# Vertex-degree weighting moved earlier, onto its own row buffer, with Activation and Vector reordering in the x2 and x3 phases

A Trainium2 kernel in raw Bass, reviewed for correctness before it was run.

## The reference

~~~python
import numpy as np
import jax
import jax.numpy as jnp
def _softmax(x, axis=-1):
    return jax.nn.softmax(x, axis=axis)
def _gelu(x):
    return jax.nn.gelu(x, approximate=True)
def _silu(x):
    return jax.nn.silu(x)
def _sigmoid(x):
    return jax.nn.sigmoid(x)
def _layernorm(x, axis=-1, eps=1e-05):
    m = jnp.mean(x, axis=axis, keepdims=True)
    v = jnp.var(x, axis=axis, keepdims=True)
    return (x - m) / jnp.sqrt(v + eps)
def _scatter_add(tgt, idx, src, axis=0):
    return tgt.at[idx].add(src)
def _segment_sum(src, seg, n):
    return jax.ops.segment_sum(src, seg, n)
kernel_name = 'mk_adj_resnorm_d4_adj_r2_2dee63'
def setup_inputs(seed: int=0):
    np.random.seed(seed)
    _w = jnp.asarray
    def _rec_inputs():
        import jax
        import jax.numpy as jnp
        _gk = jax.random.key(seed)
        x = -0.0003929 + 0.9999 * jax.random.normal(jax.random.fold_in(_gk, 1), (8, 1024, 256), jnp.float32)
        _a = jax.random.bernoulli(jax.random.fold_in(_gk, 2), 0.0078125, (8, 1024, 1024))
        _a = jnp.logical_or(_a, jnp.eye(1024, dtype=bool))
        _af = _a.astype(jnp.float32)
        _af = _af * jax.random.uniform(jax.random.fold_in(_gk, 3), (8, 1024, 1024), jnp.float32, 0.05, 1)
        adj = _af
        return (x, adj)
    x, adj = _rec_inputs()
    def _L0_gnn_setup():
        import jax, jax.numpy as jnp
        import numpy as np
        EPS = 1e-06
        key = jax.random.key(seed)
        k1, k2, k3 = jax.random.split(key, 3)
        B, N, F, O = (8, 2048, 256, 256)
        x = jax.random.normal(k1, (B, N, F), dtype=jnp.float32)
        adj = jax.random.uniform(k2, (B, N, N), dtype=jnp.float32)
        W = jax.random.normal(k3, (O, 2 * F), dtype=jnp.float32) * (1.0 / np.sqrt(2 * F))
        return {'x': x, 'adj': adj, 'W': W}
    _L0_gnn_all = _L0_gnn_setup()
    _L0_gnn_in = {k: v for k, v in _L0_gnn_all.items() if k in ('W',)}
    del _L0_gnn_all
    def _L1_gnn_setup():
        import jax, jax.numpy as jnp
        import numpy as np
        N = 4096
        F = 256
        C = 256
        key = jax.random.key(seed)
        k1, k2, k3 = jax.random.split(key, 3)
        X = jax.random.normal(k1, (1, N, F), dtype=jnp.float32)
        A = jax.random.uniform(k2, (1, N, N), dtype=jnp.float32)
        kernel = jax.random.normal(k3, (F, C), dtype=jnp.float32) * (1.0 / np.sqrt(F))
        bias = jnp.zeros((C,), dtype=jnp.float32)
        return {'X': X, 'A': A, 'kernel': kernel, 'bias': bias}
    _L1_gnn_all = _L1_gnn_setup()
    _L1_gnn_in = {k: v for k, v in _L1_gnn_all.items() if k in ('kernel', 'bias')}
    del _L1_gnn_all
    def _L2_gnn_setup():
        import jax, jax.numpy as jnp
        import numpy as np
        EPS_LN = 1e-05
        def hypergraph_conv(x, adj, W, b):
            N, C, _ = adj.shape
            H = (adj != 0).astype(x.dtype)
            w = adj.reshape(N, -1)[:, :C]
            xw = jnp.einsum('ncd,hd->nch', x, W)
            Dn = jnp.einsum('nce,ne->nc', H, w)
            Dn = jnp.where(Dn > 0, 1.0 / Dn, 0.0)
            Be = H.sum(axis=1)
            Be = jnp.where(Be > 0, 1.0 / Be, 0.0)
            m = Be[:, :, None] * jnp.einsum('nce,nch->neh', H, xw)
            out = Dn[:, :, None] * jnp.einsum('nce,neh->nch', H, m)
            return out + b
        def layer_norm(x, g, b):
            mu = jnp.mean(x, axis=-1, keepdims=True)
            var = jnp.var(x, axis=-1, keepdims=True)
            return (x - mu) * jax.lax.rsqrt(var + EPS_LN) * g + b
        key = jax.random.key(seed)
        ks = jax.random.split(key, 4)
        N, C, Din, Dh, Dout = (16, 512, 256, 512, 256)
        x = jax.random.normal(ks[0], (N, C, Din), dtype=jnp.float32)
        adj = jax.random.uniform(ks[1], (N, C, C), dtype=jnp.float32, minval=0.1, maxval=1.0)
        W1 = jax.random.normal(ks[2], (Dh, Din), dtype=jnp.float32) * (1.0 / np.sqrt(Din))
        b1 = jnp.zeros((Dh,), dtype=jnp.float32)
        gamma = jnp.ones((Dh,), dtype=jnp.float32)
        beta = jnp.zeros((Dh,), dtype=jnp.float32)
        W2 = jax.random.normal(ks[3], (Dout, Dh), dtype=jnp.float32) * (1.0 / np.sqrt(Dh))
        b2 = jnp.zeros((Dout,), dtype=jnp.float32)
        return {'x': x, 'adj': adj, 'W1': W1, 'b1': b1, 'gamma': gamma, 'beta': beta, 'W2': W2, 'b2': b2}
    _L2_gnn_all = _L2_gnn_setup()
    _L2_gnn_in = {k: v for k, v in _L2_gnn_all.items() if k in ('W1', 'b1', 'gamma', 'beta', 'W2', 'b2')}
    del _L2_gnn_all
    def _L3_gnn_setup():
        import jax, jax.numpy as jnp
        import numpy as np
        B, N, F_IN, F_HID, F_OUT = (32, 512, 256, 256, 256)
        def _gcn_layer(x, adj, W, b):
            support = jnp.einsum('bnf,fh->bnh', x, W)
            return jnp.einsum('bnm,bmh->bnh', adj, support) + b
        key = jax.random.key(seed)
        ks = jax.random.split(key, 8)
        def xavier(k, fan_in, fan_out):
            bound = float(np.sqrt(6.0 / (fan_in + fan_out)))
            return jax.random.uniform(k, (fan_in, fan_out), jnp.float32, -bound, bound)
        return {'batch_graph': jax.random.normal(ks[0], (B, N, F_IN), jnp.float32), 'adj': jax.random.uniform(ks[1], (B, N, N), jnp.float32), 'W1': xavier(ks[2], F_IN, F_HID), 'b1': jnp.zeros((F_HID,), jnp.float32), 'W2': xavier(ks[3], F_HID, F_HID), 'b2': jnp.zeros((F_HID,), jnp.float32), 'W3': xavier(ks[4], F_HID, F_OUT), 'b3': jnp.zeros((F_OUT,), jnp.float32)}
    _L3_gnn_all = _L3_gnn_setup()
    _L3_gnn_in = {k: v for k, v in _L3_gnn_all.items() if k in ('W1', 'b1', 'W2', 'b2', 'W3', 'b3')}
    del _L3_gnn_all
    return {'x': x, 'adj': adj, 'L0_gnn_W': _L0_gnn_in['W'], 'L1_gnn_kernel': _L1_gnn_in['kernel'], 'L1_gnn_bias': _L1_gnn_in['bias'], 'L2_gnn_W1': _L2_gnn_in['W1'], 'L2_gnn_b1': _L2_gnn_in['b1'], 'L2_gnn_gamma': _L2_gnn_in['gamma'], 'L2_gnn_beta': _L2_gnn_in['beta'], 'L2_gnn_W2': _L2_gnn_in['W2'], 'L2_gnn_b2': _L2_gnn_in['b2'], 'L3_gnn_W1': _L3_gnn_in['W1'], 'L3_gnn_b1': _L3_gnn_in['b1'], 'L3_gnn_W2': _L3_gnn_in['W2'], 'L3_gnn_b2': _L3_gnn_in['b2'], 'L3_gnn_W3': _L3_gnn_in['W3'], 'L3_gnn_b3': _L3_gnn_in['b3']}
def reference(x, adj, L0_gnn_W, L1_gnn_kernel, L1_gnn_bias, L2_gnn_W1, L2_gnn_b1, L2_gnn_gamma, L2_gnn_beta, L2_gnn_W2, L2_gnn_b2, L3_gnn_W1, L3_gnn_b1, L3_gnn_W2, L3_gnn_b2, L3_gnn_W3, L3_gnn_b3):
    import jax
    import jax.numpy as jnp
    def _L0_gnn_ref(x, adj, W):
        import jax, jax.numpy as jnp
        import numpy as np
        EPS = 1e-06
        deg = jnp.sum(adj, axis=-1, keepdims=True)
        agg = jnp.einsum('bij,bjf->bif', adj, x) / jnp.maximum(deg, EPS)
        cat = jnp.concatenate([x, agg], axis=2)
        out = jnp.einsum('bnf,of->bno', cat, W)
        return jax.nn.relu(out)
    def _L1_gnn_ref(X, A, kernel, bias):
        import jax, jax.numpy as jnp
        import numpy as np
        N = 4096
        F = 256
        C = 256
        Ah = A + jnp.eye(A.shape[-1], dtype=A.dtype)[None, :, :]
        dh = jax.lax.rsqrt(jnp.sum(Ah, axis=-1))
        An = dh[:, :, None] * Ah * dh[:, None, :]
        out = jnp.einsum('bnm,bmf,fc->bnc', An, X, kernel) + bias
        return jax.nn.relu(out)
    def _L2_gnn_ref(x, adj, W1, b1, gamma, beta, W2, b2):
        import jax, jax.numpy as jnp
        import numpy as np
        EPS_LN = 1e-05
        def hypergraph_conv(x, adj, W, b):
            N, C, _ = adj.shape
            H = (adj != 0).astype(x.dtype)
            w = adj.reshape(N, -1)[:, :C]
            xw = jnp.einsum('ncd,hd->nch', x, W)
            Dn = jnp.einsum('nce,ne->nc', H, w)
            Dn = jnp.where(Dn > 0, 1.0 / Dn, 0.0)
            Be = H.sum(axis=1)
            Be = jnp.where(Be > 0, 1.0 / Be, 0.0)
            m = Be[:, :, None] * jnp.einsum('nce,nch->neh', H, xw)
            out = Dn[:, :, None] * jnp.einsum('nce,neh->nch', H, m)
            return out + b
        def layer_norm(x, g, b):
            mu = jnp.mean(x, axis=-1, keepdims=True)
            var = jnp.var(x, axis=-1, keepdims=True)
            return (x - mu) * jax.lax.rsqrt(var + EPS_LN) * g + b
        h = jax.nn.relu(hypergraph_conv(x, adj, W1, b1))
        h = layer_norm(h, gamma, beta)
        y = hypergraph_conv(h, adj, W2, b2)
        return y + x
    def _L3_gnn_ref(batch_graph, adj, W1, b1, W2, b2, W3, b3):
        import jax, jax.numpy as jnp
        import numpy as np
        B, N, F_IN, F_HID, F_OUT = (32, 512, 256, 256, 256)
        def _gcn_layer(x, adj, W, b):
            support = jnp.einsum('bnf,fh->bnh', x, W)
            return jnp.einsum('bnm,bmh->bnh', adj, support) + b
        x = jax.nn.relu(_gcn_layer(batch_graph, adj, W1, b1))
        x = jax.nn.relu(_gcn_layer(x, adj, W2, b2))
        out = _gcn_layer(x, adj, W3, b3)
        return out
    x = _layernorm(x + _L0_gnn_ref(x, adj, L0_gnn_W), axis=-1)
    x = _layernorm(x + _L1_gnn_ref(x, adj, L1_gnn_kernel, L1_gnn_bias), axis=-1)
    x = _layernorm(x + _L2_gnn_ref(x, adj, L2_gnn_W1, L2_gnn_b1, L2_gnn_gamma, L2_gnn_beta, L2_gnn_W2, L2_gnn_b2), axis=-1)
    x = _layernorm(x + _L3_gnn_ref(x, adj, L3_gnn_W1, L3_gnn_b1, L3_gnn_W2, L3_gnn_b2, L3_gnn_W3, L3_gnn_b3), axis=-1)
    return x
_drawn_inputs = setup_inputs
def setup_inputs(seed=0):
    import zlib
    import numpy as np
    out = dict(_drawn_inputs(seed))
    spreads = {'L1_gnn_bias': (0.0, 0.1),
     'L2_gnn_b1': (0.0, 0.1),
     'L2_gnn_gamma': (1.0, 0.2),
     'L2_gnn_beta': (0.0, 0.283),
     'L2_gnn_b2': (0.0, 0.1),
     'L3_gnn_b1': (0.0, 0.1),
     'L3_gnn_b2': (0.0, 0.369),
     'L3_gnn_b3': (0.0, 0.635)}
    factors = {}
    for name, (base, spread) in spreads.items():
        noise = np.random.default_rng([zlib.crc32(name.encode()), seed]).standard_normal(out[name].shape)
        drawn = base * np.exp(spread * noise) if base else spread * noise
        out[name] = jnp.asarray(drawn.astype(out[name].dtype))
    for name, factor in factors.items():
        out[name] = (out[name] * factor).astype(out[name].dtype)
    return out
~~~

## The kernel before

This version passed the check below.

Parts that the change does not touch are left out, as marked.

~~~python
from contextlib import ExitStack
import concourse.bass as bass
from concourse import mybir
ALU = mybir.AluOpType
ACT = mybir.ActivationFunctionType
F32 = mybir.dt.float32
F32R = mybir.dt.float32r
P = 128
B = 8
N = 1024
F = 256
HID = 512
NT = N // P
FC = F // P
HC = HID // P
HALF = N // 2
SLOTS = 4
HT_SLOTS = 3
WCH = 10
W_L0, W_L1, W_L2A, W_L2B, W_L3 = 0, 2, 3, 5, 7
CHUNKS = 4 + 2 * NT + 2 * NT
T_LAG, Y_LAG = 3, 4
STEPS = NT + Y_LAG
WEIGHED_EARLY = 5
EPS_LN = 1e-5
EPS_DEG = 1e-6
PAIRS = range(NT // 2)
ADJ = [(h, m) for h in range(2) for m in range(NT)]
NAT = [(n, e) for n in range(NT) for e in range(2)]
class Signal:
    def __init__(self, sem, labels, before=0):
        self.sem, self.labels, self.before, self.said = sem, list(labels), before, 0
    def at(self, label, b):
        return b * len(self.labels) + (self.before + self.labels.index(label) + 1)
    def one(self, label):
        assert self.labels[self.said % len(self.labels)] == label, (label, self.labels[self.said % len(self.labels)])
        self.said += 1
        return 1
class Steps:
    def __init__(self, per_graph):
        self.per_graph, self.n = per_graph, 0
    def one(self):
        self.n += 1
        return 1
    def now(self, b):
        return b * self.per_graph + self.n
def job_labels():
# ... lines 48 to 119 left out
NORMS = [("x1", (0, 1, 2, 3)), ("x1", (4, 5)), ("x1", (6, 7))]
# ... lines 121 to 123 left out
def build(nc, x, xT, adj, adjT, weights, rows, cols, eye, out):
    ctx = ExitStack()
    with ctx:
        def sb(name, cols_, dt=F32):
            return ctx.enter_context(nc.sbuf_tensor(name, [P, cols_], dt))
        def sem(name):
            return ctx.enter_context(nc.semaphore(name))
        A_hi = sb("A_hi", NT * N, F32R)
        A_lo = sb("A_lo", NT * N, F32R)
        with nc.sbuf_tensor("y0", [P, NT * F], F32) as y0:
            pass
        slab = sb("slab", NT * N, F32R)
        stage = sb("stage", SLOTS * HALF)
        ht = sb("ht", HT_SLOTS * HALF, F32R)
        W_hi = sb("W_hi", WCH * HALF, F32R)
        W_lo = sb("W_lo", WCH * HALF, F32R)
        P_hi = sb("P_hi", NT * F, F32R)
        P_lo = sb("P_lo", NT * F, F32R)
        Q_hi = sb("Q_hi", NT * F, F32R)
        Q_lo = sb("Q_lo", NT * F, F32R)
        xres = sb("xres", NT * F)
        colsum = sb("colsum", N)
        ytmp = sb("ytmp", 4 * F)
        eye_r = sb("eye_r", 3 * P, F32R)
        rows_sb = sb("rows_sb", 5 * F)
        betaW = sb("betaW", F)
# ... lines 150 to 163 left out
        bank = [ctx.enter_context(nc.psum_tensor("bank%d" % i, [P, HALF], F32)) for i in range(8)]
# ... lines 165 to 224 left out
        def psum(label):
            return bank[place[label]]
        def apart(eng):
            eng.nop(nofuse=True)
        def adj_chunk(t, h, m):
            return t[:, N * m + HALF * h:N * m + HALF * (h + 1)]
        def fmajor(t, h, f):
            return t[:, 4 * F * h:4 * F * (h + 1)].rearrange("p (t f c) -> p t f c", t=4, f=FC)[:, :, f, :]
        def quad(ap):
# ... lines 234 to 247 left out
        def _(sp):
            sp.dma_start(cols_sb[:], cols).then_inc(const_in, 16)
            sp.dma_start(ytmp[:, 0:3 * P], eye).then_inc(const_in, 16)
            sp.dma_start(rows_sb[:], rows).then_inc(const_in, 16)
            for i in range(WCH):
# ... lines 253 to 271 left out
            def load_adj(b, n, e):
                j = J_NAT(n, e)
                if j < 4 + 2 * NT + SLOTS:
                    before = ADJ[j - 8]
                    sp.wait_ge(adj_split.sem, adj_split.at(before, b))
                    sp.wait_ge(adj_summed.sem, adj_summed.at(before, b))
                else:
                    sp.wait_ge(h_made.sem, h_made.at(NAT[j - 8 - 2 * NT], b))
                apart(sp)
                sp.dma_start(slot(slot_of(j)), adj[b, P * n:P * (n + 1), HALF * e:HALF * (e + 1)]).then_inc(stage_full[slot_of(j)], 16)
            def graph(b, last):
                for m in range(NT):
                    load_adjT(b, 1, m)
                for n, e in NAT:
                    load_adj(b, n, e)
                sp.wait_ge(psum_read.sem, psum_read.at(("cnt",), b))
                apart(sp)
                sp.dma_start(colsum[:], adj[b, 0:1, :].broadcast_to([P, N])).then_inc(w_in, 16)
                if not last:
                    sp.wait_ge(bank_done.sem, bank_done.at(("hT", NT - 1), b))
                    load_xT(b + 1)
                    for m in range(NT):
                        load_adjT(b + 1, 0, m)
                for g in PAIRS:
                    sp.wait_ge(norm_ready.sem, norm_ready.at(("x4", (2 * g, 2 * g + 1)), b))
                    apart(sp)
                    sp.dma_start(out[b, 2 * P * g:2 * P * (g + 1), :].rearrange("(t p) c -> p t c", p=P),
                                 xres[:, 2 * F * g:2 * F * (g + 1)].rearrange("p (t c) -> p t c", t=2)).then_inc(stored, 16)
                if not last:
                    sp.wait_ge(stored, (b + 1) * (16 * 4))
# ... lines 302 to 314 left out
        def _(pe):
            def product(o, stat, mov, start, stop, signal=None):
                passes = [(s, v) for i, s in enumerate(stat) for k, v in enumerate(mov) if i + k < 2]
                for i, (s, v) in enumerate(passes):
# ... lines 319 to 366 left out
            def graph(b, last):
# ... lines 368 to 379 left out
                for h in range(2):
# ... lines 381 to 386 left out
                    for m, tiles in [(m, range(4)) for m in range(NT)] if h == 0 else [(m, (i,)) for i in range(4) for m in range(NT)]:
                        if h == 0 and m % 2 == 0:
                            pe.wait_ge(split_ready.sem, split_ready.at(("S0", m // 2), b))
                        if tiles[0] == 0:
                            pe.wait_ge(adj_split.sem, adj_split.at((h, m), b))
# ... lines 392 to 454 left out
                for s in range(STEPS):
# ... lines 456 to 463 left out
                    if 0 <= t < NT:
                        label = ("hT", t)
                        open_bank(label, b)
                        pe.wait_ge(norm_ready.sem, norm_ready.at(("h", (t,)), b))
                        for j in range(HC):
                            mm = nc.tensor.transpose(psum(label)[:, P * j:P * (j + 1)], slot(t % SLOTS)[:, P * j:P * (j + 1)], eye_r[:, P:2 * P].bitcast(F32))
# ... lines 470 to 533 left out
                    pe.wait_ge(beta_made, HC)
                for j in range(2):
                    mm = nc.tensor.matmul(bank[0][:, 0:F], ytmp[:, P * (2 * i + j):P * (2 * i + j + 1)], slot((W_L2B + i) % SLOTS)[:, F * j:F * (j + 1)],
                                          start=(i == 0 and j == 0), stop=(i == 1 and j == 1))
                mm.then_inc(beta_done, 1)
            pe.wait_ge(last_read.sem, 1)
            pe.wait_ge(w_split, WCH)
            with pe.Fori(0, B - 1) as b:
                graph(b, False)
            graph(B - 1, True)
        @block.scalar
        def _(act):
            def hi(label, dst, src, b, scale=1.0):
                nc.scalar.activation(dst, src, ACT.Identity if not isinstance(scale, float) else ACT.Copy, scale=scale).then_inc(hi_ready.sem, hi_ready.one(label))
            def hi_job(label, dst, b):
                act.wait_ge(bank_done.sem, bank_done.at(label, b))
                hi(label, dst, psum(label)[:] if len(label) == 2 else quad(psum(label)[:]), b)
            def refill(b, h, m):
                act.wait_ge(stage_full[slot_of(J_ADJ(h, m))], landed(J_ADJ(h, m), b))
                nc.scalar.copy(adj_chunk(A_hi, h, m), slot(slot_of(J_ADJ(h, m)))).then_inc(adj_hi.sem, adj_hi.one((h, m)))
            def split_xT(b, q):
                act.wait_ge(stage_full[slot_of(J_XT(q))], landed(J_XT(q), b))
                nc.scalar.copy(Q_hi[:, q * HALF:(q + 1) * HALF], slot(slot_of(J_XT(q)))).then_inc(xt_hi.sem, xt_hi.one(q))
            def root(norm, b):
                act.wait_ge(var_ready.sem, var_ready.at(norm, b))
                i = stat_slot(norm)
                v = mv[:, 2 * i:2 * (i + len(norm[1]))].rearrange("p (t k) -> p t k", k=2)[:, :, 1]
                nc.scalar.activation(std[:, i:i + len(norm[1])], v, ACT.Sqrt, bias=eps[:]).then_inc(std_ready.sem, std_ready.one(norm))
            def graph(b, last):
                for g in PAIRS:
                    hi_job(("S0", g), P_hi[:, 2 * F * g:2 * F * (g + 1)], b)
                def copy_xw(g):
                    act.wait_ge(bank_done.sem, bank_done.at(("XW", g), b))
                    nc.scalar.copy(y0[:, 2 * F * g:2 * F * (g + 1)], psum(("XW", g))[:]).then_inc(xw_copied.sem, xw_copied.one(g))
                def root_degrees(h):
                    act.wait_ge(deg_ready.sem, deg_ready.at(h, b))
                    nc.scalar.activation(dh[:, 4 * h:4 * h + 4], deg[:, 4 * h:4 * h + 4], ACT.Sqrt, bias=ones[:]).then_inc(sqdeg_ready.sem, sqdeg_ready.one(h))
                def x1_hi(norm):
                    act.wait_ge(dh_ready.sem, dh_ready.at(norm[1][0] // 4, b))
                    act.wait_ge(norm_ready.sem, norm_ready.at(norm, b))
                    for t in norm[1]:
                        hi(("x1", t), Q_hi[:, F * t:F * (t + 1)], xres[:, F * t:F * (t + 1)], b, dh[:, t:t + 1])
# ... lines 576 to 586 left out
                root(NORMS[2], b)
                x1_hi(NORMS[1])
                x1_hi(NORMS[2])
                def x2(g):
                    norm = ("x2", (2 * g, 2 * g + 1))
                    act.wait_ge(norm_ready.sem, norm_ready.at(norm, b))
                    for t in norm[1]:
                        hi(("x2", t), P_hi[:, F * t:F * (t + 1)], xres[:, F * t:F * (t + 1)], b)
                for label in (("U", 0, 0), ("U", 0, 1), ("U", 1, 0)):
                    hi_job(label, fmajor(P_hi, label[1], label[2]), b)
                root(("x2", (0, 1)), b)
                hi_job(("U", 1, 1), fmajor(P_hi, 1, 1), b)
                for g in PAIRS:
                    if g + 1 in PAIRS:
                        root(("x2", (2 * g + 2, 2 * g + 3)), b)
                    x2(g)
                def edges(kind):
                    for e in range(NT):
                        if kind == "T" and e == 0:
                            act.wait_ge(be_ready.sem, be_ready.at(0, b))
                        act.wait_ge(bank_done.sem, bank_done.at((kind, e // 2), b))
                        hi((kind, e), Q_hi[:, F * e:F * (e + 1)], psum((kind, e // 2))[:, F * (e % 2):F * (e % 2 + 1)], b, be[:, e:e + 1])
                edges("T")
                for h in range(2):
                    for f in range(FC):
                        hi_job(("Z", h, f), fmajor(P_hi, h, f), b)
                for s in range(STEPS):
                    t = s - T_LAG
                    if 0 <= t < NT:
                        hi_job(("hT", t), Q_hi[:, HALF * (t % SLOTS):HALF * (t % SLOTS + 1)], b)
                    if s < NT:
                        act.wait_ge(psum_read.sem, psum_read.at(("h", s), b))
                        nc.scalar.activation(slot(s % SLOTS), slot(s % SLOTS), ACT.Relu).then_inc(relu_ready.sem, relu_ready.one(("h", s)))
                    if 1 <= s <= NT:
                        root(("h", (s - 1,)), b)
                    if 0 <= s - Y_LAG < NT and (s - Y_LAG) % 2:
                        g = (s - Y_LAG) // 2
                        act.wait_ge(psum_read.sem, psum_read.at(("y", g), b))
                        hi(("y", g), P_hi[:, 2 * F * g:2 * F * (g + 1)], ytmp[:, 2 * F * (g % 2):2 * F * (g % 2 + 1)], b)
                edges("T2")
                def x3T(g):
                    hi_job(("x3T", g), R_hi[:, 2 * F * g:2 * F * (g + 1)], b)
                def a_hi(k, g):
                    hi_job(("A%d" % k, g), S_hi[:, 2 * F * g:2 * F * (g + 1)], b)
                root(("x3", (0, 1)), b)
                root(("x3", (2, 3)), b)
                x3T(0)
                x3T(1)
                root(("x3", (4, 5)), b)
                a_hi(1, 0)
                a_hi(1, 1)
                root(("x3", (6, 7)), b)
                for g in (2, 3):
                    x3T(g)
                    a_hi(1, g)
                i = 0
                for k in (1, 2, 3):
                    if k > 1:
                        for g in PAIRS:
                            a_hi(k, g)
                    if k == 2 and not last:
                        for q in range(4):
                            split_xT(b + 1, q)
                    if k < 3:
                        for h in range(2):
                            for f in range(FC):
                                label = ("X%d" % k, h, f)
                                y = ytmp[:, 2 * F * (i % 2):2 * F * (i % 2 + 1)]
                                act.wait_ge(bank_done.sem, bank_done.at(label, b))
                                if i >= 2:
                                    act.wait_ge(split_ready.sem, split_ready.at(xlabels[i - 2], b))
                                bias = cols_sb[:, 8 + 2 * (k - 1) + f:9 + 2 * (k - 1) + f]
                                nc.scalar.activation(y, psum(label)[:], ACT.Relu, bias=bias).then_inc(relu_ready.sem, relu_ready.one(label))
                                nc.scalar.activation(fmajor(R_hi, h, f), quad(psum(label)[:]), ACT.Relu, bias=bias).then_inc(hi_ready.sem, hi_ready.one(label))
                                i += 1
                for g in PAIRS:
                    if g >= 2 and not last:
                        if g == 2:
                            act.wait_ge(bank_done.sem, bank_done.at(("L3", 1), b))
                        for m in range(4 * (g - 2), 4 * (g - 1)):
                            refill(b + 1, 0, m)
                    root(("x4", (2 * g, 2 * g + 1)), b)
                act.wait_ge(norm_ready.sem, norm_ready.at(("x4", (6, 7)), b))
            for i in range(WCH):
                if i in (W_L2B, W_L2B + 1):
                    act.wait_ge(w_scaled, 2 * (i - W_L2B + 1))
                act.wait_ge(stage_full[i % SLOTS], 16 * (i // SLOTS + 1))
                nc.scalar.copy(W_hi[:, i * HALF:(i + 1) * HALF], slot(i % SLOTS)).then_inc(w_hi_done, 1)
            act.wait_ge(const_made, 3)
            for q in range(4):
                split_xT(0, q)
            for m in range(NT):
                refill(0, 0, m)
            with act.Fori(0, B - 1) as b:
                graph(b, False)
            graph(B - 1, True)
        @block.vector
        def _(dve):
            steps = Steps(DVE_STEPS)
            def link(ins, b):
                ins.then_inc(dve_step, steps.one())
                dve.wait_ge(dve_step, steps.now(b))
            def lo(label, hi_part, lo_part, src, b, scale=None, signal=None):
                dve.wait_ge(hi_ready.sem, hi_ready.at(label, b))
                if scale is None:
                    ins = nc.vector.tensor_tensor(lo_part, src, hi_part.bitcast(F32), ALU.subtract)
                else:
                    ins = nc.vector.scalar_tensor_tensor(out=lo_part, in0=src, scalar=scale, in1=hi_part.bitcast(F32), op0=ALU.mult, op1=ALU.subtract)
                ins.then_inc(split_ready.sem, split_ready.one(label))
            def lo_job(label, h_, l_, b):
                lo(label, h_, l_, psum(label)[:] if len(label) == 2 else quad(psum(label)[:]), b)
            def refill(b, h, m):
# ... lines 699 to 701 left out
            def split_xT(b, q):
                dve.wait_ge(xt_hi.sem, xt_hi.at(q, b))
                c = slice(q * HALF, (q + 1) * HALF)
                nc.vector.tensor_tensor(Q_lo[:, c], slot(slot_of(J_XT(q))), Q_hi[:, c].bitcast(F32), ALU.subtract).then_inc(xt_split.sem, xt_split.one(q))
            def make_h(b, n, e):
                dve.wait_ge(stage_full[slot_of(J_NAT(n, e))], landed(J_NAT(n, e), b))
                nc.vector.tensor_scalar(slab[:, N * n + HALF * e:N * n + HALF * (e + 1)], slot(slot_of(J_NAT(n, e))), 0.0, None, ALU.not_equal)\
                    .then_inc(h_made.sem, h_made.one((n, e)))
            def make_ht(b, c):
                if c >= HT_SLOTS:
# ... lines 712 to 718 left out
            def make_htl(b, g, e):
# ... lines 720 to 724 left out
                elif c in (22, 28):
                    dve.wait_ge(bank_done.sem, bank_done.at(("L2", 0 if c == 22 else 1), b))
                a = N * e + 2 * P * g
                nc.vector.tensor_scalar(htl_slot(g, e), A_hi[:, a:a + 2 * P].bitcast(F32), 0.0, None, ALU.not_equal)\
                    .then_inc(htl_made.sem, htl_made.one((g, e)))
            def gather(norm, srcs):
                for k, src in enumerate(srcs):
                    ins = nc.vector.bn_stats(stats[:, 6 * (stat_slot(norm) + k):6 * (stat_slot(norm) + k + 1)], src)
                ins.then_inc(dve_step, steps.one())
            def moments(norm, b):
                i = stat_slot(norm)
                n = len(norm[1])
                dve.wait_ge(dve_step, steps.now(b))
                apart(dve)
                for k in range(n):
                    ins = nc.vector.bn_aggr(mv[:, 2 * (i + k):2 * (i + k + 1)], stats[:, 6 * (i + k):6 * (i + k + 1)])
                ins.then_inc(var_ready.sem, var_ready.one(norm))
                dve.wait_ge(var_ready.sem, var_ready.at(norm, b))
                m = mv[:, 2 * i:2 * (i + n)].rearrange("p (t k) -> p t k", k=2)[:, :, 0]
                nc.vector.tensor_scalar(negm[:, i:i + n], m, -1.0, None, ALU.mult)
            def statistics(norm, srcs, b):
                gather(norm, srcs)
                moments(norm, b)
            def invert(norm, b):
# ... lines 749 to 751 left out
                nc.vector.reciprocal(rstd[:, i:i + n], std[:, i:i + n]).then_inc(rstd_ready.sem, rstd_ready.one(norm))
            def tile_(t, i):
                return t[:, F * i:F * (i + 1)]
            def degrees(h, b):
                label = ("deg", h)
                c = slice(4 * h, 4 * h + 4)
                dve.wait_ge(bank_done.sem, bank_done.at(label, b))
                nc.vector.tensor_copy(deg[:, c], psum(label)[:, 0:4]).then_inc(psum_read.sem, psum_read.one(label))
                dve.wait_ge(psum_read.sem, psum_read.at(label, b))
                link(nc.vector.tensor_scalar(rdeg[:, c], deg[:, c], EPS_DEG, None, ALU.max), b)
                nc.vector.reciprocal(rdeg[:, c], rdeg[:, c]).then_inc(deg_ready.sem, deg_ready.one(h))
# ... lines 763 to 765 left out
            def graph(b, last):
# ... lines 767 to 770 left out
                def x1_read(norm):
                    for t in norm[1]:
# ... lines 773 to 777 left out
                        nc.vector.scalar_tensor_tensor(out=y, in0=psum(("L0", g))[:, F * (t % 2):F * (t % 2 + 1)], scalar=rdeg[:, t:t + 1], in1=y, op0=ALU.mult, op1=ALU.add)\
                            .then_inc(psum_read.sem, psum_read.one(("L0", t)))
                def x1_stat(norm):
                    dve.wait_ge(psum_read.sem, psum_read.at(("L0", norm[1][-1]), b))
                    relu_add(norm, y0, 0)
                def relu_add(norm, y_all, skip):
# ... lines 784 to 808 left out
                def x2_sum(g):
                    norm = ("x2", (2 * g, 2 * g + 1))
                    dve.wait_ge(bank_done.sem, bank_done.at(("L1", g), b))
                    if g >= 2:
                        dve.wait_ge(norm_ready.sem, norm_ready.at(("x2", (2 * g - 4, 2 * g - 3)), b))
                    for t in norm[1]:
                        nc.vector.scalar_tensor_tensor(out=tile_(ytmp, t % 4), in0=psum(("L1", g))[:, F * (t % 2):F * (t % 2 + 1)], scalar=dh[:, t:t + 1],
                                                       in1=rows_sb[:, 0:F], op0=ALU.mult, op1=ALU.add).then_inc(psum_read.sem, psum_read.one(("L1", t)))
                def x2_stat(g):
                    dve.wait_ge(psum_read.sem, psum_read.at(("L1", 2 * g + 1), b))
                    relu_add(("x2", (2 * g, 2 * g + 1)), ytmp, 4 * (g // 2))
                def x2_invert(g):
                    invert(("x2", (2 * g, 2 * g + 1)), b)
                def x2_split(g):
                    for t in (2 * g, 2 * g + 1):
                        lo(("x2", t), tile_(P_hi, t), tile_(P_lo, t), tile_(xres, t), b)
                for label, chunks in ((("U", 0, 0), NAT[:8]), (("U", 0, 1), NAT[8:10]), (("U", 1, 0), NAT[10:12])):
                    for n, e in chunks:
                        make_h(b, n, e)
                    lo_job(label, fmajor(P_hi, label[1], label[2]), fmajor(P_lo, label[1], label[2]), b)
                for n, e in NAT[12:]:
                    make_h(b, n, e)
                x2_sum(0)
                x2_stat(0)
                x2_invert(0)
                lo_job(("U", 1, 1), fmajor(P_hi, 1, 1), fmajor(P_lo, 1, 1), b)
                for g in (1, 2, 3):
                    x2_sum(g)
                    x2_stat(g)
                    x2_split(g - 1)
                    x2_invert(g)
                def weigh(n):
                    junk = stage[:, N * (n % 2):N * (n % 2 + 1)]
                    if n >= 2:
                        dve.wait_ge(dve_step, steps.now(b) - 1)
                    nc.vector.tensor_tensor_reduce(junk, slab[:, N * n:N * (n + 1)].bitcast(F32), colsum[:], 1.0, 0.0, ALU.mult, ALU.add, dn[:, n:n + 1]).then_inc(dve_step, steps.one())
                dve.wait_ge(bank_done.sem, bank_done.at(("cnt",), b))
                nc.vector.tensor_scalar(be[:], psum(("cnt",))[:, 0:NT], 1.0, None, ALU.max).then_inc(psum_read.sem, psum_read.one(("cnt",)))
                dve.wait_ge(psum_read.sem, psum_read.at(("cnt",), b))
                nc.vector.reciprocal(be[:], be[:]).then_inc(be_ready.sem, be_ready.one(0))
                x2_split(3)
                for c in range(HT_SLOTS):
                    make_ht(b, c)
                dve.wait_ge(w_in, b * 16 + 16)
                for n in range(WEIGHED_EARLY):
                    weigh(n)
                def edges(kind, tiles=range(NT)):
                    dve.wait_ge(be_ready.sem, be_ready.at(0, b))
                    for e in tiles:
                        if e % 2 == 0:
                            dve.wait_ge(hi_ready.sem, hi_ready.at((kind, e + 1), b))
                        lo((kind, e), tile_(Q_hi, e), tile_(Q_lo, e), psum((kind, e // 2))[:, F * (e % 2):F * (e % 2 + 1)], b, be[:, e:e + 1])
                edges("T", range(0, 4))
                make_ht(b, 3)
                edges("T", (4, 5))
                make_ht(b, 4)
                edges("T", (6, 7))
                for c in range(5, NT + 2):
                    make_ht(b, c)
                    if c == 7:
                        weigh(WEIGHED_EARLY)
                lo_job(("Z", 0, 0), fmajor(P_hi, 0, 0), fmajor(P_lo, 0, 0), b)
                make_ht(b, NT + 2)
                lo_job(("Z", 0, 1), fmajor(P_hi, 0, 1), fmajor(P_lo, 0, 1), b)
                for c in range(NT + 3, 2 * NT):
                    make_ht(b, c)
                    if c in (NT + 3, NT + 5):
                        weigh(NT - 2 + (c - NT) // 5)
                dve.wait_ge(dve_step, steps.now(b))
                link(nc.vector.tensor_scalar(dmask[:], dn[:], 0.0, None, ALU.is_gt), b)
                link(nc.vector.tensor_tensor(dn[:], dn[:], dmask[:], ALU.mult), b)
                link(nc.vector.scalar_tensor_tensor(out=dn[:], in0=dn[:], scalar=1.0, in1=dmask[:], op0=ALU.add, op1=ALU.subtract), b)
                link(nc.vector.reciprocal(dn[:], dn[:]), b)
                link(nc.vector.tensor_tensor(dn[:], dn[:], dmask[:], ALU.mult), b)
                lo_job(("Z", 1, 0), fmajor(P_hi, 1, 0), fmajor(P_lo, 1, 0), b)
                lo_job(("Z", 1, 1), fmajor(P_hi, 1, 1), fmajor(P_lo, 1, 1), b)
                for s in range(STEPS):
                    if s < NT:
                        dve.wait_ge(bank_done.sem, bank_done.at(("h", s), b))
                        if s >= SLOTS:
                            dve.wait_ge(bank_done.sem, bank_done.at(("hT", s - SLOTS), b))
                        nc.vector.scalar_tensor_tensor(out=slot(s % SLOTS), in0=psum(("h", s))[:], scalar=dn[:, s:s + 1], in1=rows_sb[:, F:F + HID], op0=ALU.mult, op1=ALU.add)\
                            .then_inc(psum_read.sem, psum_read.one(("h", s)))
                    if 1 <= s <= NT:
                        dve.wait_ge(relu_ready.sem, relu_ready.at(("h", s - 1), b))
# ... lines 894 to 900 left out
                    if 0 <= s - Y_LAG < NT and (s - Y_LAG) % 2:
# ... lines 902 to 905 left out
                        nc.vector.tensor_tensor(ytmp[:, 2 * F * (g % 2):2 * F * (g % 2 + 1)].rearrange("p (t c) -> p t c", t=2), psum(("y", g))[:].rearrange("p (t c) -> p t c", t=2),
                                                betaW[:].unsqueeze(1).to_broadcast([P, 2, F]), ALU.add).then_inc(psum_read.sem, psum_read.one(("y", g)))
                    if 1 <= s <= NT:
                        invert(("h", (s - 1,)), b)
                htl = [(g, e) for g in PAIRS for e in range(NT)]
                for g, e in htl[:6]:
                    make_htl(b, g, e)
                edges("T2", range(0, 6))
                make_htl(b, *htl[6])
                edges("T2", (6,))
                make_htl(b, *htl[7])
                edges("T2", (7,))
                for g, e in htl[8:12]:
                    make_htl(b, g, e)
                def x3_sum(g):
                    norm = ("x3", (2 * g, 2 * g + 1))
                    dve.wait_ge(bank_done.sem, bank_done.at(("L2", g), b))
                    if g >= 2:
                        dve.wait_ge(norm_ready.sem, norm_ready.at(("x3", (2 * g - 4, 2 * g - 3)), b))
                    for t in norm[1]:
                        nc.vector.scalar_tensor_tensor(out=tile_(ytmp, t % 4), in0=psum(("L2", g))[:, F * (t % 2):F * (t % 2 + 1)], scalar=dn[:, t:t + 1],
                                                       in1=rows_sb[:, 3 * F:4 * F], op0=ALU.mult, op1=ALU.add).then_inc(psum_read.sem, psum_read.one(("L2", t)))
                    dve.wait_ge(psum_read.sem, psum_read.at(("L2", 2 * g + 1), b))
                    y = ytmp[:, 2 * F * (g % 2):2 * F * (g % 2 + 1)]
                    link(nc.vector.scalar_tensor_tensor(out=y, in0=xres[:, 2 * F * g:2 * F * (g + 1)], scalar=2.0, in1=y, op0=ALU.mult, op1=ALU.add), b)
                def x3_stat(g):
                    norm = ("x3", (2 * g, 2 * g + 1))
                    statistics(norm, [tile_(ytmp, t % 4) for t in norm[1]], b)
                def x3_invert(g):
                    invert(("x3", (2 * g, 2 * g + 1)), b)
                def x3T(g):
                    c = slice(2 * F * g, 2 * F * (g + 1))
                    lo_job(("x3T", g), R_hi[:, c], R_lo[:, c], b)
                def a_lo(k, g):
                    c = slice(2 * F * g, 2 * F * (g + 1))
                    lo_job(("A%d" % k, g), S_hi[:, c], S_lo[:, c], b)
                dve.wait_ge(ylo_ready.sem, ylo_ready.at(3, b))
                x3_sum(0)
                for g, e in htl[12:16]:
                    make_htl(b, g, e)
                x3_stat(0)
                for g, e in htl[16:22]:
                    make_htl(b, g, e)
                x3_invert(0)
                x3_sum(1)
                for g, e in htl[22:28]:
                    make_htl(b, g, e)
                x3_stat(1)
                for g, e in htl[28:]:
                    make_htl(b, g, e)
                x3_invert(1)
                x3T(0)
                x3_sum(2)
                x3T(1)
                x3_stat(2)
                a_lo(1, 0)
                x3_invert(2)
                x3_sum(3)
                a_lo(1, 1)
                x3_stat(3)
                x3_invert(3)
                for g in (2, 3):
                    x3T(g)
                    a_lo(1, g)
                i = 0
                for k in (1, 2, 3):
                    if k > 1:
                        for g in PAIRS:
                            a_lo(k, g)
                    if k == 2 and not last:
                        for q in range(4):
# ... lines 977 to 984 left out
                for g in PAIRS:
# ... lines 986 to 991 left out
                    if g >= 2:
                        dve.wait_ge(norm_ready.sem, norm_ready.at(("x4", (2 * g - 4, 2 * g - 3)), b))
                    for t in norm[1]:
                        nc.vector.tensor_tensor(tile_(ytmp, t % 4), psum(("L3", g))[:, F * (t % 2):F * (t % 2 + 1)], tile_(xres, t), ALU.add)\
# ... lines 996 to 1000 left out
            dve.wait_ge(const_in, 48)
            nc.vector.tensor_copy(eye_r[:], ytmp[:, 0:3 * P]).then_inc(const_made, 1)
            nc.vector.memset(ones[:], 1.0).then_inc(const_made, 1)
            nc.vector.memset(eps[:], EPS_LN).then_inc(const_made, 1)
            dve.wait_ge(const_made, 3)
            for j in range(HC):
                nc.vector.tensor_scalar(ytmp[:, P * j:P * (j + 1)], cols_sb[:, 4 + j:5 + j].to_broadcast([P, P]), 1.0, None, ALU.mult).then_inc(beta_made, 1)
            for i in range(WCH):
                s = slot(i % SLOTS)
                if i in (W_L2B, W_L2B + 1):
                    dve.wait_ge(beta_done, i - W_L2B + 1)
                    for j in range(2):
                        g = 2 * (i - W_L2B) + j
                        nc.vector.tensor_scalar(s[:, F * j:F * (j + 1)], s[:, F * j:F * (j + 1)], cols_sb[:, g:g + 1], None, ALU.mult).then_inc(w_scaled, 1)
                dve.wait_ge(w_hi_done, i + 1)
                c = slice(i * HALF, (i + 1) * HALF)
# ... lines 1017 to 1026 left out
        def _(pool):
            def sum_adj(b, h, m):
# ... lines 1029 to 1034 left out
                else:
                    pool.wait_ge(adj_summed.sem, adj_summed.at((h, m - 1), b))
                    ins = nc.gpsimd.tensor_tensor(acc, acc, s, ALU.add)
                ins.then_inc(adj_summed.sem, adj_summed.one((h, m)))
            def apply(norm, srcs, dsts, b):
                pool.wait_ge(rstd_ready.sem, rstd_ready.at(norm, b))
                apart(pool)
                i = stat_slot(norm)
                for k, (s, d) in enumerate(zip(srcs, dsts)):
                    ins = nc.gpsimd.tensor_scalar(d, s, negm[:, i + k:i + k + 1], rstd[:, i + k:i + k + 1], ALU.add, ALU.mult)
                ins.then_inc(norm_ready.sem, norm_ready.one(norm))
            def apply_tiles(norm, b):
                apply(norm, [ytmp[:, F * (t % 4):F * (t % 4 + 1)] for t in norm[1]], [xres[:, F * t:F * (t + 1)] for t in norm[1]], b)
            def graph(b, last):
# ... lines 1049 to 1053 left out
                for n, e in NAT:
                    pool.wait_ge(h_made.sem, h_made.at((n, e), b))
                    acc = colsum[:, HALF * e:HALF * (e + 1)]
                    src = slab[:, N * n + HALF * e:N * n + HALF * (e + 1)].bitcast(F32)
# ... lines 1058 to 1060 left out
                    else:
                        pool.wait_ge(h_summed.sem, h_summed.at((n - 1, e), b))
                        ins = nc.gpsimd.tensor_tensor(acc, acc, src, ALU.add)
                    ins.then_inc(h_summed.sem, h_summed.one((n, e)))
                for norm in NORMS[3:7]:
                    apply_tiles(norm, b)
                for s in range(STEPS):
                    if 1 <= s <= NT:
                        apply(("h", (s - 1,)), [slot((s - 1) % SLOTS)], [slot((s - 1) % SLOTS)], b)
                    if 0 <= s - Y_LAG < NT and (s - Y_LAG) % 2:
                        g = (s - Y_LAG) // 2
                        pool.wait_ge(hi_ready.sem, hi_ready.at(("y", g), b))
                        c = slice(2 * F * g, 2 * F * (g + 1))
                        nc.gpsimd.tensor_tensor(P_lo[:, c], ytmp[:, 2 * F * (g % 2):2 * F * (g % 2 + 1)], P_hi[:, c].bitcast(F32), ALU.subtract)\
# ... lines 1075 to 1093 left out
DVE_STEPS = 49
def stat_slot(norm):
    return norm[1][0] % 4
def kernel(**inputs):
# ... lines 1098 to 1126 left out
    aps = [nc.dram_tensor(k + "_dram", v.shape, F32, kind="ExternalInput").ap() for k, v in arrays.items()]
    out = nc.dram_tensor("out_dram", (B, N, F), F32, kind="ExternalOutput").ap()
# ... lines 1129 to 1132 left out
~~~

## The change

The per-graph weighting (`weigh`) used to wait until `colsum` had been counted and reloaded with adjacency row 0. The row now has its own buffer, `w_row`, placed over `ht` and loaded after the graph's first support job is done. Five of the eight reductions can then run between the `make_h` chunks, with `ytmp` as throwaway output. The remaining three run before the first `make_ht`. The x3 statistics are split into gather and moments so that `a_lo` fills the gap, unscaled splits use a plain copy, and a closing Activation wait is dropped.

~~~diff
--- before.py
+++ after.py
@@ -20,9 +20,8 @@
 W_L0, W_L1, W_L2A, W_L2B, W_L3 = 0, 2, 3, 5, 7
 CHUNKS = 4 + 2 * NT + 2 * NT
 T_LAG, Y_LAG = 3, 4
 STEPS = NT + Y_LAG
-WEIGHED_EARLY = 5
 EPS_LN = 1e-5
 EPS_DEG = 1e-6
 PAIRS = range(NT // 2)
 ADJ = [(h, m) for h in range(2) for m in range(NT)]
@@ -133,8 +132,10 @@
         with nc.sbuf_tensor("y0", [P, NT * F], F32) as y0:
             pass
         slab = sb("slab", NT * N, F32R)
         stage = sb("stage", SLOTS * HALF)
+        with nc.sbuf_tensor("w_row", [P, N], F32) as w_row:
+            pass
         ht = sb("ht", HT_SLOTS * HALF, F32R)
         W_hi = sb("W_hi", WCH * HALF, F32R)
         W_lo = sb("W_lo", WCH * HALF, F32R)
         P_hi = sb("P_hi", NT * F, F32R)
@@ -281,13 +282,13 @@
                 sp.dma_start(slot(slot_of(j)), adj[b, P * n:P * (n + 1), HALF * e:HALF * (e + 1)]).then_inc(stage_full[slot_of(j)], 16)
             def graph(b, last):
                 for m in range(NT):
                     load_adjT(b, 1, m)
+                sp.wait_ge(bank_done.sem, bank_done.at(("S0", 0), b))
+                apart(sp)
+                sp.dma_start(w_row[:], adj[b, 0:1, :].broadcast_to([P, N])).then_inc(w_in, 16)
                 for n, e in NAT:
                     load_adj(b, n, e)
-                sp.wait_ge(psum_read.sem, psum_read.at(("cnt",), b))
-                apart(sp)
-                sp.dma_start(colsum[:], adj[b, 0:1, :].broadcast_to([P, N])).then_inc(w_in, 16)
                 if not last:
                     sp.wait_ge(bank_done.sem, bank_done.at(("hT", NT - 1), b))
                     load_xT(b + 1)
                     for m in range(NT):
@@ -542,10 +543,11 @@
                 graph(b, False)
             graph(B - 1, True)
         @block.scalar
         def _(act):
-            def hi(label, dst, src, b, scale=1.0):
-                nc.scalar.activation(dst, src, ACT.Identity if not isinstance(scale, float) else ACT.Copy, scale=scale).then_inc(hi_ready.sem, hi_ready.one(label))
+            def hi(label, dst, src, b, scale=None):
+                ins = nc.scalar.copy(dst, src) if scale is None else nc.scalar.activation(dst, src, ACT.Identity, scale=scale)
+                ins.then_inc(hi_ready.sem, hi_ready.one(label))
             def hi_job(label, dst, b):
                 act.wait_ge(bank_done.sem, bank_done.at(label, b))
                 hi(label, dst, psum(label)[:] if len(label) == 2 else quad(psum(label)[:]), b)
             def refill(b, h, m):
@@ -595,12 +597,14 @@
                 for label in (("U", 0, 0), ("U", 0, 1), ("U", 1, 0)):
                     hi_job(label, fmajor(P_hi, label[1], label[2]), b)
                 root(("x2", (0, 1)), b)
                 hi_job(("U", 1, 1), fmajor(P_hi, 1, 1), b)
-                for g in PAIRS:
-                    if g + 1 in PAIRS:
-                        root(("x2", (2 * g + 2, 2 * g + 3)), b)
-                    x2(g)
+                for g in (1, 2, 3):
+                    if g > 1:
+                        x2(g - 2)
+                    root(("x2", (2 * g, 2 * g + 1)), b)
+                x2(2)
+                x2(3)
                 def edges(kind):
                     for e in range(NT):
                         if kind == "T" and e == 0:
                             act.wait_ge(be_ready.sem, be_ready.at(0, b))
@@ -631,10 +635,10 @@
                 root(("x3", (0, 1)), b)
                 root(("x3", (2, 3)), b)
                 x3T(0)
                 x3T(1)
+                a_hi(1, 0)
                 root(("x3", (4, 5)), b)
-                a_hi(1, 0)
                 a_hi(1, 1)
                 root(("x3", (6, 7)), b)
                 for g in (2, 3):
                     x3T(g)
@@ -665,9 +669,8 @@
                             act.wait_ge(bank_done.sem, bank_done.at(("L3", 1), b))
                         for m in range(4 * (g - 2), 4 * (g - 1)):
                             refill(b + 1, 0, m)
                     root(("x4", (2 * g, 2 * g + 1)), b)
-                act.wait_ge(norm_ready.sem, norm_ready.at(("x4", (6, 7)), b))
             for i in range(WCH):
                 if i in (W_L2B, W_L2B + 1):
                     act.wait_ge(w_scaled, 2 * (i - W_L2B + 1))
                 act.wait_ge(stage_full[i % SLOTS], 16 * (i // SLOTS + 1))
@@ -821,14 +824,25 @@
                     invert(("x2", (2 * g, 2 * g + 1)), b)
                 def x2_split(g):
                     for t in (2 * g, 2 * g + 1):
                         lo(("x2", t), tile_(P_hi, t), tile_(P_lo, t), tile_(xres, t), b)
-                for label, chunks in ((("U", 0, 0), NAT[:8]), (("U", 0, 1), NAT[8:10]), (("U", 1, 0), NAT[10:12])):
-                    for n, e in chunks:
-                        make_h(b, n, e)
-                    lo_job(label, fmajor(P_hi, label[1], label[2]), fmajor(P_lo, label[1], label[2]), b)
-                for n, e in NAT[12:]:
-                    make_h(b, n, e)
+                def weigh(n):
+                    if n == 0:
+                        dve.wait_ge(w_in, b * 16 + 16)
+                        dve.wait_ge(h_made.sem, h_made.at((1, 1), b))
+                    else:
+                        dve.wait_ge(dve_step, steps.now(b))
+                    if n == 5:
+                        dve.wait_ge(norm_ready.sem, norm_ready.at(("x2", (6, 7)), b))
+                    nc.vector.tensor_tensor_reduce(ytmp[:], slab[:, N * n:N * (n + 1)].bitcast(F32), w_row[:], 1.0, 0.0, ALU.mult, ALU.add, dn[:, n:n + 1]).then_inc(dve_step, steps.one())
+                for n in range(NT):
+                    make_h(b, n, 0)
+                    make_h(b, n, 1)
+                    if n in (1, 2, 4, 5, 7):
+                        weigh((1, 2, 4, 5, 7).index(n))
+                    if n in (3, 4, 5):
+                        f = n - 3
+                        lo_job(("U", f // 2, f % 2), fmajor(P_hi, f // 2, f % 2), fmajor(P_lo, f // 2, f % 2), b)
                 x2_sum(0)
                 x2_stat(0)
                 x2_invert(0)
                 lo_job(("U", 1, 1), fmajor(P_hi, 1, 1), fmajor(P_lo, 1, 1), b)
@@ -836,23 +850,18 @@
                     x2_sum(g)
                     x2_stat(g)
                     x2_split(g - 1)
                     x2_invert(g)
-                def weigh(n):
-                    junk = stage[:, N * (n % 2):N * (n % 2 + 1)]
-                    if n >= 2:
-                        dve.wait_ge(dve_step, steps.now(b) - 1)
-                    nc.vector.tensor_tensor_reduce(junk, slab[:, N * n:N * (n + 1)].bitcast(F32), colsum[:], 1.0, 0.0, ALU.mult, ALU.add, dn[:, n:n + 1]).then_inc(dve_step, steps.one())
                 dve.wait_ge(bank_done.sem, bank_done.at(("cnt",), b))
                 nc.vector.tensor_scalar(be[:], psum(("cnt",))[:, 0:NT], 1.0, None, ALU.max).then_inc(psum_read.sem, psum_read.one(("cnt",)))
                 dve.wait_ge(psum_read.sem, psum_read.at(("cnt",), b))
                 nc.vector.reciprocal(be[:], be[:]).then_inc(be_ready.sem, be_ready.one(0))
                 x2_split(3)
+                for n in (5, 6, 7):
+                    weigh(n)
+                dve.wait_ge(dve_step, steps.now(b))
                 for c in range(HT_SLOTS):
                     make_ht(b, c)
-                dve.wait_ge(w_in, b * 16 + 16)
-                for n in range(WEIGHED_EARLY):
-                    weigh(n)
                 def edges(kind, tiles=range(NT)):
                     dve.wait_ge(be_ready.sem, be_ready.at(0, b))
                     for e in tiles:
                         if e % 2 == 0:
@@ -864,18 +873,13 @@
                 make_ht(b, 4)
                 edges("T", (6, 7))
                 for c in range(5, NT + 2):
                     make_ht(b, c)
-                    if c == 7:
-                        weigh(WEIGHED_EARLY)
                 lo_job(("Z", 0, 0), fmajor(P_hi, 0, 0), fmajor(P_lo, 0, 0), b)
                 make_ht(b, NT + 2)
                 lo_job(("Z", 0, 1), fmajor(P_hi, 0, 1), fmajor(P_lo, 0, 1), b)
                 for c in range(NT + 3, 2 * NT):
                     make_ht(b, c)
-                    if c in (NT + 3, NT + 5):
-                        weigh(NT - 2 + (c - NT) // 5)
-                dve.wait_ge(dve_step, steps.now(b))
                 link(nc.vector.tensor_scalar(dmask[:], dn[:], 0.0, None, ALU.is_gt), b)
                 link(nc.vector.tensor_tensor(dn[:], dn[:], dmask[:], ALU.mult), b)
                 link(nc.vector.scalar_tensor_tensor(out=dn[:], in0=dn[:], scalar=1.0, in1=dmask[:], op0=ALU.add, op1=ALU.subtract), b)
                 link(nc.vector.reciprocal(dn[:], dn[:]), b)
@@ -914,9 +918,9 @@
                 make_htl(b, *htl[6])
                 edges("T2", (6,))
                 make_htl(b, *htl[7])
                 edges("T2", (7,))
-                for g, e in htl[8:12]:
+                for g, e in htl[8:14]:
                     make_htl(b, g, e)
                 def x3_sum(g):
                     norm = ("x3", (2 * g, 2 * g + 1))
                     dve.wait_ge(bank_done.sem, bank_done.at(("L2", g), b))
@@ -927,11 +931,13 @@
                                                        in1=rows_sb[:, 3 * F:4 * F], op0=ALU.mult, op1=ALU.add).then_inc(psum_read.sem, psum_read.one(("L2", t)))
                     dve.wait_ge(psum_read.sem, psum_read.at(("L2", 2 * g + 1), b))
                     y = ytmp[:, 2 * F * (g % 2):2 * F * (g % 2 + 1)]
                     link(nc.vector.scalar_tensor_tensor(out=y, in0=xres[:, 2 * F * g:2 * F * (g + 1)], scalar=2.0, in1=y, op0=ALU.mult, op1=ALU.add), b)
+                def x3_gather(g):
+                    gather(("x3", (2 * g, 2 * g + 1)), [tile_(ytmp, t % 4) for t in (2 * g, 2 * g + 1)])
                 def x3_stat(g):
-                    norm = ("x3", (2 * g, 2 * g + 1))
-                    statistics(norm, [tile_(ytmp, t % 4) for t in norm[1]], b)
+                    x3_gather(g)
+                    moments(("x3", (2 * g, 2 * g + 1)), b)
                 def x3_invert(g):
                     invert(("x3", (2 * g, 2 * g + 1)), b)
                 def x3T(g):
                     c = slice(2 * F * g, 2 * F * (g + 1))
@@ -940,9 +946,9 @@
                     c = slice(2 * F * g, 2 * F * (g + 1))
                     lo_job(("A%d" % k, g), S_hi[:, c], S_lo[:, c], b)
                 dve.wait_ge(ylo_ready.sem, ylo_ready.at(3, b))
                 x3_sum(0)
-                for g, e in htl[12:16]:
+                for g, e in htl[14:16]:
                     make_htl(b, g, e)
                 x3_stat(0)
                 for g, e in htl[16:22]:
                     make_htl(b, g, e)
@@ -956,13 +962,14 @@
                 x3_invert(1)
                 x3T(0)
                 x3_sum(2)
                 x3T(1)
-                x3_stat(2)
+                x3_gather(2)
                 a_lo(1, 0)
+                moments(("x3", (4, 5)), b)
                 x3_invert(2)
+                a_lo(1, 1)
                 x3_sum(3)
-                a_lo(1, 1)
                 x3_stat(3)
                 x3_invert(3)
                 for g in (2, 3):
                     x3T(g)
~~~

## The check

The check is the build for the chip, then a run in the instruction-level simulator with its race detector on. The run must end, and the outputs must be finite and agree with the reference within bounds. The ways it can end:

A. it passes
B. a data race: two accesses to the same memory (SBUF, PSUM or DRAM) that nothing orders, a PSUM bank conflict among them
C. a semaphore race: a wait that different increments can meet, or an increment or clear that is not ordered with a wait and can change what the wait sees
D. deadlock or hang: instructions wait on each other for ever, whether the build finds the cycle, the simulator stops, or the run times out
E. NaN or inf turns up in an output or on the way
F. wrong values: finite, but they differ from the reference by more than the check allows
G. a read of memory that was never written or still holds another tile's data, or an access out of bounds
H. the build refuses the kernel: no space, an operand or instruction that the hardware rules do not allow, or a check of the builder such as low-precision accumulation
I. the chip stops the program with an error

## The review, before the run

**`w_row` over `ht`.** `w_row` is freed before `ht` is allocated, the same trick as `y0` over `slab`. It therefore covers `ht` slots 0 and 1 (1024 of 1536 columns).
- The load waits for `bank_done.at(("S0", 0), b)`. The tensor engine runs in order, so graph b-1's reads of `ht` are finished.
- `weigh(0)` waits for `w_in` at `b * 16 + 16`, matching one 16-count DMA per graph.
- The first `make_ht` comes after `dve.wait_ge(dve_step, steps.now(b))`, so all eight reductions have finished reading. Safe.

**`slab` reads.**
- `weigh(0)` waits for `h_made` (1,1), which covers tiles 0 and 1.
- `weigh(2)` waits for `weigh(1)`, issued after `make_h(2, *)`.
- `weigh(3)` and `weigh(4)` wait for reductions issued after their tiles were made.
- `weigh(5..7)` follow many waits. Safe.

**Step count.** There are 8 weighs, 5 `dn` links, 2 degree links, 23 gathers and 4 x3 links. One link in each of 7 `relu_add` calls, a hidden body, makes 49. `DVE_STEPS` stays right, and splitting `x3_stat` adds no step.

**Signal order.** `split_ready`, `hi_ready`, `var_ready` and `std_ready` keep their label order. The x2 loop on Activation unrolls to the same sequence as before.

**Deadlock.**
- SP waits on S0, which needs no natural-layout adjacency.
- A1(0) cannot need x3 tiles (4,5), because the old code already ran `a_lo(1, 0)` before `x3_invert(2)`.
- `a_lo(1, 1)` now precedes `x3_sum(3)`. This hangs only if A1(1) takes the bank of L2(3), whose placement is hidden. With eight banks that looks unlikely.
- `htl[12:14]` moves ahead of the L2(0) wait. The explicit waits at 22 and 28 suggest slot reuse starts only there.

**Dropped Activation wait on x4.** The next graph's first Activation writes follow S0 and XW on the tensor engine, and `root` follows `var_ready`. No unordered access found.

**`colsum`.** It loses a DMA writer and a Vector reader, so its hazards shrink.

**`ytmp` as junk.** This is the new sharing, and it has to be closed on both sides of each group.
- Before `weigh(0)`: the last users were x4 of the previous graph, ordered through the x1 norms. Closed.
- Between weighs: each waits for `steps.now(b)`. Closed.
- Before `weigh(5)`: `norm_ready` for x2 (6,7) covers the Pool reads. Closed.
- After `weigh(7)`: the `dve_step` wait. Closed.
- After `weigh(4)`: nothing closes it.

At n=7 the loop issues `weigh(4)`, which writes all 1024 columns of `ytmp`. No `lo_job` follows, since n is not in (3, 4, 5). The next call is `x2_sum(0)`. Its only wait is `bank_done.at(("L1", 0), b)`, because the `norm_ready` wait needs g >= 2. It then writes `tile_(ytmp, 0)` and `tile_(ytmp, 1)`, columns 0 to 511.

The L1(0) wait does not imply that `weigh(4)` is complete. L1(0) needs the U splits, and the last split before this point is issued at n=5. The increment on `weigh(4)` is `dve_step`, which is next waited on inside `relu_add`, after these writes. So two Vector writes to the same bytes have no semaphore that orders them.

The Trainium skill's VectorE page (DVE perf modes) says the per-op drain is a start-to-start gap, not a visibility fence. It measures same-engine read-after-write hazards, not this write-after-write case. The earlier code nevertheless guards such pairs. Old `weigh` waited for `steps.now(b) - 1` exactly when a junk half was reused. Setup waits for `const_made` before overwriting the `ytmp` columns that its own copy read. No visible passing pair of this kind goes without a wait.

In-order execution would probably still give right values, so the race detector would be what objects. The remaining doubt is whether it treats same-engine writes as ordered.

**Numerics and dtypes.** `nc.scalar.copy` into float32r is already used in `refill`. The reduction's operands are equivalent. No unwritten reads seen.

Least trusted: the junk output `ytmp[:]` of `weigh(4)` against the first write in `x2_sum(0)`.

A 0.30, B 0.60, C 0.01, D 0.04, E 0.01, F 0.02, G 0.01, H 0.01, I 0.00

Forecast: B.

## The result

The version failed with a data race.

~~~text
RaceCondition: Single-core race (core 0)
WRITE(ytmp) without proper synchronization with prior op WRITE(ytmp) which is DVE instruction #123, but this WRITE is only synchronized with DVE instructions through #117.
Prior Instruction I-5930 : DVE TENSOR_TENSOR_REDUCE wait:S[dve_step]>=R[DVE_tmp_5927] out=[dt.float32@ytmp_set:[[1024, 128], [1, 1024]], dt.float32@dn_set+4:[[8, 128], [1, 1]]] in=[dt.float32@slab_set+4096:[[8192, 128], [1, 1024]], dt.float32@w_row_set:[[1024, 128], [1, 1024]], 0, 1] isa_opcode=174 verify=True op_name=TENSOR_TENSOR_REDUCE rd1_en=True subdim=0 shape=CustomDveShape.TTSS imm2=0.0 row=1 perf_max=0 stateful=False 
Current Instruction I-5934 : DVE TensorScalarPtr wait:S[bank_done]>=R[DVE_tmp_5931] out=[dt.float32@ytmp_set:[[1024, 128], [1, 256]]] in=[dt.float32@bank1_set:[[512, 128], [1, 256]], dt.float32@dh_set:[[8, 128], [1, 1]], dt.float32@rows_sb_set:[[1280, 128], [1, 256]]] op0=AluOpType.mult reverse0=False op1=AluOpType.add reverse1=False apply_transpose=False is_tensor_scalar_addr=False is_scalar_tensor_tensor=True is_tensor_tensor_scan=False negate_second_output=False  update:S[psum_read]++1
~~~

## The repair

A later version passed the same check. Against the failing version:

~~~diff
--- before.py
+++ after.py
@@ -836,18 +836,19 @@
                     nc.vector.tensor_tensor_reduce(ytmp[:], slab[:, N * n:N * (n + 1)].bitcast(F32), w_row[:], 1.0, 0.0, ALU.mult, ALU.add, dn[:, n:n + 1]).then_inc(dve_step, steps.one())
                 for n in range(NT):
                     make_h(b, n, 0)
                     make_h(b, n, 1)
                     if n in (1, 2, 4, 5, 7):
                         weigh((1, 2, 4, 5, 7).index(n))
                     if n in (3, 4, 5):
                         f = n - 3
                         lo_job(("U", f // 2, f % 2), fmajor(P_hi, f // 2, f % 2), fmajor(P_lo, f // 2, f % 2), b)
+                dve.wait_ge(dve_step, steps.now(b))
                 x2_sum(0)
                 x2_stat(0)
                 x2_invert(0)
                 lo_job(("U", 1, 1), fmajor(P_hi, 1, 1), fmajor(P_lo, 1, 1), b)
                 for g in (1, 2, 3):
                     x2_sum(g)
                     x2_stat(g)
                     x2_split(g - 1)
                     x2_invert(g)
~~~

## Why

**The fault.** `weigh` throws its elementwise product into `ytmp[:]`, all 1024 columns. The last early reduction is issued in the final trip of the new loop, at n = 7, by `weigh((1, 2, 4, 5, 7).index(n))`, which is `weigh(4)`. No `lo_job` follows, because 7 is not in (3, 4, 5).

The next call is `x2_sum(0)`. Its `norm_ready` wait is skipped because `g >= 2` is false. That leaves `dve.wait_ge(bank_done.sem, bank_done.at(("L1", g), b))`. It then writes `tile_(ytmp, 0)`, inside the bytes that `weigh(4)` writes.

**Matching the message.**
- The current instruction writes 256 columns at the start of `ytmp`, reads `dh_set` at offset 0, waits on `bank_done` and updates `psum_read`. That is `x2_sum(0)` at t = 0.
- The prior instruction has `dn_set+4` and `slab_set+4096`. Read as element offsets, both give n = 4, since 4096 = 4 × 1024. Read as bytes, both would give n = 1.
- The instruction numbers decide it. Count back from #123 as `weigh(4)`: `make_h` (7,1) is #122, (7,0) is #121, (6,1) is #120 and (6,0) is #119. The `lo_job` for U (1,0) is #118 and `weigh(3)` is #117.
- #117 is what `weigh(4)`'s own `dve.wait_ge(dve_step, steps.now(b))` covers. Its own increment had not been issued when that wait was computed. `weigh(1)` does not fit, because `weigh(2)` waits for it.

At `x2_sum(0)` the Vector engine has therefore waited for its own work only through `weigh(3)`. The `bank_done` wait adds nothing later. The increment on `weigh(4)` exists, but nobody waits for it before the overlapping write.

**Why the earlier version was free of this.** The junk output went to halves of `stage`, and all reductions came after the x2 phase. The change put the junk into the buffer that `x2_sum` fills and placed five of the eight reductions before `x2_sum(0)`. The second group, `weigh(5)` to `weigh(7)`, is closed on both sides: a `norm_ready` wait for x2 (6,7) before it and a `dve_step` wait after it. The first group has no closing wait.

**The repair.** It is one line after the loop and before `x2_sum(0)`: `dve.wait_ge(dve_step, steps.now(b))`. By then `steps.one()` has been called for `weigh(4)`, so the value includes that increment. The increment sits on the reduction itself, so the wait is a real completion order and cures the fault. It adds no increment, so `DVE_STEPS = 49` stays right.

Everything else in the change is kept, and that version passed: `w_row` over `ht`, the earlier load, `nc.scalar.copy` in `hi`, the reordered `root`, `x2` and `a_hi`, the dropped x4 wait, and the x3 gather and moments. None of these is part of the fault.

**What is not settled.** The report names one pair. Whether the t = 1 write, which overlaps in the same way, would also have been reported was not run. The registers in the waits show the body of `dve.Fori`.

## On a chip

Harm on a chip is not shown: both writes come from the one Vector queue, and what the Trainium skill's VectorE page (DVE perf modes) measures is stale same-engine reads, not write after write. The page reports two stale cases between Vector instructions: a `[P,1]` statistic read as the next op's scalar operand, and a copy of the tail of a tile just written, where roughly the writer's last 32 bf16 columns were stale. `x2_sum(0)` only overwrites columns 0 to 511 of 1024, away from that tail, so right values look likely. This is an inference from that page and the code; no chip run is shown, and the code relies on an order that no semaphore wait enforces.

## The review in hindsight

The review was right in both letter and place. The deciding step was to list `ytmp` as a new shared buffer and ask what closes each side of each group of reductions, which ended in "After `weigh(4)`: nothing closes it." It then checked that the `norm_ready` wait needs g >= 2 and that `dve_step` is next waited on only after the writes.

One supporting sentence is loose: "L1(0) needs the U splits, and the last split before this point is issued at n=5." The split of U (1,1) is issued after `x2_invert(0)`, behind the wait on L1(0), so L1(0) cannot need all of them. The report's #117 lies before the U (1,0) split, counted as #118, so the wait did not cover that one either. The conclusion stands, since every candidate precedes `weigh(4)`.

The 0.30 left for a pass rested on whether the checker takes same-engine writes as ordered. The run answers that, for this pair of Vector writes, it does not.

## What to carry to other kernels

When a throwaway output is moved into a live scratch buffer, treat it as a full write and find the wait before the first instruction and after the last instruction of each group that uses it. Here the race detector reported two Vector writes to the same SBUF bytes that no semaphore wait ordered; queue order did not count. An increment on the last instruction orders nothing until someone waits for it, so compare the step value of the latest wait with the step of the write it should cover.
